# A change to a kernel

A Trainium2 kernel in raw Bass. Each change is traced through the code before it is run; then its result is given, and at the end why.

## The inputs

The reference program's inputs, by name, type and shape:

~~~text
L0_attn_X: float32 [1, 1024, 256]
L0_attn_ln_w: float32 [256]
L0_attn_ln_b: float32 [256]
L0_attn_W_in: float32 [256, 768]
L0_attn_W_out: float32 [256, 256]
L0_ffn_Wg: float32 [8, 256, 256]
L0_ffn_Wu: float32 [8, 256, 256]
L0_ffn_Wd: float32 [8, 256, 256]
L0_ffn_Ga: float32 [2, 256, 64]
L0_ffn_Gb: float32 [2, 64, 256]
L0_ffn_Ua: float32 [2, 256, 64]
L0_ffn_Ub: float32 [2, 64, 256]
L0_ffn_Da: float32 [2, 256, 64]
L0_ffn_Db: float32 [2, 64, 256]
L0_ffn_Wr: float32 [256, 8]
L0_ffn_temperature: float32 [1]
L1_attn_Wq: float32 [256, 2048]
L1_attn_Wk: float32 [256, 2048]
L1_attn_Wv: float32 [256, 2048]
L1_attn_Wb: float32 [256, 16]
L1_attn_bb: float32 [16]
L1_attn_Wg: float32 [256, 2048]
L1_attn_Wo: float32 [2048, 256]
L1_attn_qconv_w: float32 [2048, 4]
L1_attn_qconv_b: float32 [2048]
L1_attn_kconv_w: float32 [2048, 4]
L1_attn_kconv_b: float32 [2048]
L1_attn_qn_w: float32 [128]
L1_attn_qn_b: float32 [128]
L1_attn_kn_w: float32 [128]
L1_attn_kn_b: float32 [128]
L1_ffn_gate_weight: float32 [16, 256]
L1_ffn_gate_up_weights: float32 [16, 352, 256]
L1_ffn_down_weights: float32 [16, 256, 176]
L1_ffn_shared_gate_up: float32 [704, 256]
L1_ffn_shared_down: float32 [256, 352]
~~~

## The kernel

This version passes the check below. Parts that the changes do not touch are left out, as marked.

~~~python
import math
from contextlib import ExitStack
import numpy as np
import concourse.bass as bass
import concourse.mybir as mybir
F32 = mybir.dt.float32
F32R = mybir.dt.float32r
BF16 = mybir.dt.bfloat16
ALU = mybir.AluOpType
ACT = mybir.ActivationFunctionType
AX = mybir.AxisListType.X
P = 128
T = 1024
NT = T // P
D = 256
DK = D // P
HALF = 512
# ... lines 18 to 26 left out
    def sb(self, name, shape, dt=F32):
        return self.ctx.enter_context(self.nc.sbuf_tensor(f"{self.tag}_{name}", shape, dt))
    def ps(self, name, shape, dt=F32):
        return self.ctx.enter_context(self.nc.psum_tensor(f"{self.tag}_{name}", shape, dt))
    def sem(self, name):
        handle = self.ctx.enter_context(self.nc.semaphore(f"{self.tag}_{name}"))
        self.numbers.append(handle.num)
        return handle
# ... lines 35 to 41 left out
def split_small(dve, parts, src):
    dve.tensor_copy(parts[0], src)
    dve.drain()
# ... lines 45 to 61 stand in the diff
        ln_rows, inner_wb = s.sb("ln_rows", [2 * DK, P]), s.sb("inner_wb", [P, 2, DK])
        rope = s.sb("rope", [P, NT, 2, ROT // 2])
        half_scale = s.sb("half_scale", [P, 1])
        w_qk, w_swap = s.sb("w_qk", [P, DK, NGROUP, 2 * SIDE]), s.sb("w_swap", [P, DK, 2 * SIDE])
# ... lines 66 to 88 stand in the diff
        turned = [b[:, :].rearrange("p (k t) -> p k t", k=DK) for b in (ps_ctx, ps_turn, ps_ctx, ps_turn)]
        ps_table = [[ps_q[0], ps_q[1]], [ps_q[2], ps_k[0]]]
        ps_first = [[ps_k[1], ps_k[2]], [ps_k[0], ps_q[2]]]
        ps_ln = ps_k[1][:, 0:2 * DK]
        ps_v = [ps_q[0], ps_q[1], ps_k[1], ps_k[2]]
        sem = s.sem
# ... lines 95 to 99 left out
        var_ready, rstd_ready, inner_ready, x_turned, xT_ready = (
            sem(n) for n in ("var_ready", "rstd_ready", "inner_ready", "x_turned", "xT_ready"))
        shift_ready, rope_ready, table_turned, table_ready = (
# ... lines 103 to 123 stand in the diff
        SWAPPED_AFTER = {1: 2, 2: 3, 6: 4, 7: 5}
        PREPARED_AFTER = {0: 0, 1: 1, 2: 2, 3: 3, 7: 4, 8: 5}
        FIRST_STACKED = 3
        PREFETCH_AFTER = 14
        def units():
            for g in range(SLOTS_ALL * NT):
                kk = g - K_LAG
                w = kk - W_LAG
                yield (g // NT, g % NT, g if g < UNITS else None, kk if 0 <= kk < UNITS else None,
                       w // 2 if w % 2 and 0 < w < UNITS else None)
# ... lines 134 to 149 stand in the diff
                    sp.wait_ge(piece_copied, 2 * (n + 1))
                    if n >= 2:
                        sp.wait_ge(prepared, n - 1)
                    for e in range(2):
                        sp.dma_start(temps[n % 2][e:P:2, 1, :], plain_half(n)[1 - e:P:2, :]).then_inc(swapped[n % 2], 16)
# ... lines 155 to 162 left out
                sp.dma_start(w_v[:, :, :], w_in[:, :, 2 * D:3 * D]).then_inc(v_loaded, 16)
                for m in range(2):
                    for k in range(DK):
# ... lines 166 to 182 stand in the diff
                        stack_head(other)
                    if h in SWAPPED_AFTER:
                        swap(SWAPPED_AFTER[h])
                    if h == PREFETCH_AFTER:
                        prefetch(sp)
            @block.gpsimd
            def _(pool):
                one = dict(scalar1=1.0, scalar2=0.0, op0=ALU.mult, op1=ALU.add)
# ... lines 191 to 195 left out
                def rope_tables():
# ... lines 197 to 201 left out
                    cos, sin = (rope[:, :, n, :].rearrange("p c (o j) -> p c o j", o=1).to_broadcast((P, NT, P // DH, ROT // 2))
                                for n in range(2))
                    first, second = (slice(e, ROT - 1 + e, 2) for e in range(2))
                    pool.tensor_scalar(rows[0][:, :, :, first], cos, **one)
                    pool.tensor_scalar(rows[0][:, :, :, second], cos, **one)
                    pool.tensor_scalar(rows[1][:, :, :, first], sin, scalar1=-1.0, scalar2=0.0, op0=ALU.mult, op1=ALU.add)
# ... lines 208 to 216 stand in the diff
                        w, out = (q.rearrange("p (h d) -> p h d", d=DH) for q in (w_qk[:, k, 0, :], w_swap[:, k, :]))
                        first, second = (slice(e, ROT - 1 + e, 2) for e in range(2))
                        pool.tensor_scalar(out[:, :, first], w[:, :, second], **one)
                        pool.tensor_scalar(out[:, :, second], w[:, :, first], **one)
                        pool.tensor_scalar(out[:, :, ROT:DH], w[:, :, ROT:DH], **one).then_inc(w_swapped, 1)
                def prepare(n):
# ... lines 223 to 229 stand in the diff
                    pool.tensor_tensor(other, other, tables[:, 1, cols], ALU.mult)
                    pool.drain()
                    pool.tensor_tensor(plain, plain, other, ALU.add)
# ... lines 233 to 259 stand in the diff
                    out = context[:, :, h * DH:(h + 1) * DH].rearrange("p (b c) d -> p c b d", b=2)
                    weights = inv[:, h % 2, :, :].rearrange("p c (b o) -> p c b o", o=1).to_broadcast((P, 4, 2, DH))
                    pool.tensor_tensor(out, whole[:, h % 2, :, :, 0:DH], weights, ALU.mult).then_inc(normed, 1)
                pool.memset(ident[:, :], 0.0)
                pool.memset(identb[:, :], 0.0)
# ... lines 265 to 273 left out
                power(1)
                swap_weights()
# ... lines 276 to 283 stand in the diff
                    if h in PREPARED_AFTER:
                        prepare(PREPARED_AFTER[h])
                    if h >= 2:
                        weigh_ctx(h - 2)
                weigh_ctx(NH - 2)
                weigh_ctx(NH - 1)
            @block.tensor
            def _(pe):
# ... lines 292 to 298 left out
                def turn_ln():
                    pe.wait_ge(ln_loaded, 32)
                    pe.transpose(ps_ln, ln_rows[:, :], ident[0:2 * DK, 0:2 * DK]).then_inc(ln_turned, 1)
# ... lines 302 to 325 left out
                def project_values(n):
                    pe.wait_ge(v_loaded, 16)
                    if n >= 2:
                        pe.wait_ge(rotated, 1)
# ... lines 330 to 334 left out
                def project_piece(n, r):
                    first = n % 2 * HALF + r * HALF // 2
# ... lines 337 to 341 left out
                    if 2 * n + r == FIRST_TURN:
                        pe.wait_ge(max_copied, 1)
                    project(piece_ps, w_qk[:, :, 1 + n // 2, :], slice(first, first + HALF // 2)).then_inc(pieced, 1)
                def turn_max(h):
# ... lines 346 to 348 left out
                    elif h == 1:
                        pe.wait_ge(piece_copied, len(PIECE_AT))
                    elif h == 2:
# ... lines 352 to 358 stand in the diff
                    if h + 3 <= NH:
# ... lines 360 to 389 stand in the diff
                    if p == 0 and h >= 1:
                        pe.wait_ge(ctx_copied, h)
                    for odd in range(2):
                        for b in range(2):
                            j = 2 * b + odd
                            i = pe.matmul(ps_ctx[j * VW:(j + 1) * VW, :], v[:, 2 * p + odd, h, :],
                                          probs[:, (2 * w + odd) % PB, b * HALF:(b + 1) * HALF],
# ... lines 397 to 413 left out
                for n, u, g, kk, w in units():
                    if u == U_MAX and 1 <= n <= NH:
# ... lines 416 to 426 stand in the diff
                        weigh(w)
                turn_ctx(NH - 1)
            @block.scalar
            def _(act):
                def copy_table(n, half):
                    act.wait_ge(table_turned, 2 * n + half + 1)
                    act.activation(tables[:, n, half * HALF:(half + 1) * HALF], ps_table[n][half][:, :], ACT.Copy,
                                   scale=half_scale[:, 0:1]).then_inc(table_ready, 1)
                def copy_ln():
                    act.wait_ge(ln_turned, 1)
                    act.activation(inner_wb[:, :, :].rearrange("p n k -> p (n k)"), ps_ln, ACT.Copy).then_inc(ln_copied, 1)
# ... lines 438 to 444 left out
                    i.then_inc(xT_ready, 1)
                def high(half):
# ... lines 447 to 456 stand in the diff
                        act.wait_ge(v_ones, 1)
                    for c in range(2):
                        i = act.activation(v[:, 2 * n + c, :, 0:DH],
                                           ps_v[n][:, c * D:(c + 1) * D].rearrange("p (h d) -> p h d", h=NH), ACT.Copy)
                    i.then_inc(v_copied, 1)
# ... lines 462 to 465 left out
                def copy_piece(n, r):
                    act.wait_ge(pieced, 2 * n + r + 1)
                    if n < 2:
                        act.wait_ge(low_done, n + 1)
                    act.activation(plain_half(n)[:, r * HALF // 2:(r + 1) * HALF // 2], piece_ps, ACT.Copy)\
# ... lines 471 to 495 stand in the diff
                    act.dma_start(ln_rows[n * DK:(n + 1) * DK, :], rows).then_inc(ln_loaded, 16)
                copy_ln()
# ... lines 498 to 501 left out
                copy_table(1, 0)
                copy_table(1, 1)
# ... lines 504 to 515 stand in the diff
                for n in range(4):
                    copy_values(n)
# ... lines 518 to 534 stand in the diff
                    dve.wait_ge(x_loaded[j], 16)
                    tiles = slice(2 * j, 2 * j + 2)
# ... lines 537 to 551 left out
                def products(half):
                    cols = slice(half * HALF, (half + 1) * HALF)
                    if half == 0:
                        dve.wait_ge(table_ready, 4)
                    for m in range(2):
                        dve.wait_ge(projected, 2 * half + m + 1)
                        dve.tensor_tensor(temps[half][:, m, :], ps_first[half][m][:, :], tables[:, m, cols], ALU.mult)
                def rotate(half):
# ... lines 560 to 583 stand in the diff
                        dve.tensor_tensor(whole_max[h % 2][:, :], row_max[:, :, 0], row_max[:, :, 1], ALU.max)\
# ... lines 585 to 596 stand in the diff
                variance(0)
                variance(1)
# ... lines 599 to 603 left out
                norm(3)
                dve.scalar_tensor_tensor(shift[:, :], mean_var[:, :, 0], -1.0, rstd[:, :, 0], ALU.mult, ALU.mult)\
# ... lines 606 to 621 stand in the diff
class Tail:
    JOBS = 4
    def __init__(self, s, tag, ident, neg_half, x, xn, x_parts, acc, turned, second_norm=True):
        self.ident, self.neg_half, self.x, self.xn, self.parts = ident, neg_half, x, xn, x_parts
# ... lines 626 to 633 left out
        (self.first_var, self.second_var, self.first_rstd, self.second_rstd, self.taken, self.shifted, self.xn_ready,
         self.x_fixed, self.x_turned, self.high_done, self.low_done) = (s.sem(f"{tag}_{n}") for n in (
# ... lines 636 to 646 left out
    def minus_mean(self, dve, j, m):
        both = slice(2 * j, 2 * j + 2)
        return dve.scalar_tensor_tensor(self.shift[m][:, both], self.mean_var[m][:, both, 0], -1.0, self.rstd[m][:, both],
                                        ALU.mult, ALU.mult)
    def dve_first(self, dve, j, summed, count):
        dve.wait_ge(summed, count)
        self.variance(dve, j, "first", lambda c: self.acc[j][:, c, :]).then_inc(self.first_var, 1)
# ... lines 654 to 659 left out
            i = dve.scalar_tensor_tensor(self.x[:, t, :], self.acc[j][:, c, :], self.rstd["first"][:, t:t + 1],
                                         self.x[:, t, :], ALU.mult, ALU.add)
# ... lines 662 to 668 left out
    def dve_low(self, dve, j):
        cols = slice(2 * j * P, (2 * j + 2) * P)
        dve.wait_ge(self.high_done, j + 1)
        dve.tensor_tensor(self.parts[1][:, :, cols], self.turned[j], self.parts[0][:, :, cols].bitcast(F32), ALU.subtract)\
            .then_inc(self.low_done, 1)
    def power(self, pool, j, m):
        both = slice(2 * j, 2 * j + 2)
        return pool.tensor_tensor(self.rstd[m][:, both], self.var_eps[m][:, both], self.neg_half[:, 0:2], ALU.pow)
    def pool_first(self, pool, j):
        pool.wait_ge(self.first_var, j + 1)
        self.power(pool, j, "first").then_inc(self.first_rstd, 1)
# ... lines 680 to 692 left out
    def act_high(self, act, j):
        cols = slice(2 * j * P, (2 * j + 2) * P)
        act.wait_ge(self.x_turned, j + 1)
        act.activation(self.parts[0][:, :, cols], self.turned[j], ACT.Copy).then_inc(self.high_done, 1)
# ... lines 697 to 705 left out
FE = 256
FK = FE // P
# ... lines 708 to 730 left out
    dve.tensor_reduce(mask, greater, axis=AX, op=ALU.add)
    dve.drain()
    yield dve.tensor_scalar(mask, mask, float(top), None, ALU.is_lt)
def over(nc, s, name, shape):
    with Scope(nc, f"{s.tag}_raw") as under:
        raw = under.sb(name, shape)
    return raw, s.sb(f"{name}_low", shape, F32R)
def golden_block(nc, ident, neg_half, x, xn, context, x_parts, w_outs, experts_raw, weights, lora, earlier, w_dram, prefetch, used_numbers):
# ... lines 739 to 741 left out
    with Scope(nc, "gold") as s:
        with Scope(nc, "gold_first") as first:
            ctx_high, ctx_low = (first.sb(f"ctx_{n}", [P, DK, T], F32R) for n in ("high", "low"))
# ... lines 745 to 751 left out
        high = [s.sb(f"high{b}", [P, 2, DK, FE], F32R) for b in range(2)]
# ... lines 753 to 757 left out
        parts = [[s.sb(f"part{m}{b}", [P, HALF], F32R) for m in range(2)] for b in range(PART_RING)]
# ... lines 759 to 773 left out
        sem = s.sem
        ctx_turned, ctx_high_done, ctx_low_done = sem("ctx_turned"), sem("ctx_high_done"), sem("ctx_low_done")
# ... lines 776 to 788 left out
        high_done, low_dve, low_pool, used = sem("high_done"), sem("low_dve"), sem("low_pool"), sem("used")
# ... lines 790 to 798 left out
        with nc.Block() as block:
            @block.sync
            def _(sp):
                def load_expert(e, dst, done):
                    for m, W in enumerate((Wg, Wu)):
                        sp.dma_start(dst[:, m, :, :], W[e].rearrange("(k p) f -> p k f", p=P)).then_inc(done, 16)
# ... lines 805 to 819 left out
                sp.dma_start(temp[:, :], temperature.rearrange("(o n) -> o n", o=1).to_broadcast((P, 1))).then_inc(r_loaded, 16)
# ... lines 821 to 840 left out
            def _(pe):
                def turn_context(h):
                    for k in range(DK):
# ... lines 844 to 846 left out
                        i.then_inc(ctx_turned, 1)
# ... lines 848 to 860 left out
                def turn_low_rank():
                    pe.wait_ge(a_loaded, 16 * 4 * len(lora))
                    for m in range(3):
                        for k in range(FK):
                            at = (FK * m + k) * P
# ... lines 866 to 878 left out
                def score():
                    pe.wait_ge(wr_split, 1)
                    pe.wait_ge(tail0.taken, 4)
                    pe.wait_ge(tail0.low_done, 4)
                    for half in range(2):
                        cols = slice(half * HALF, (half + 1) * HALF)
# ... lines 885 to 898 left out
                def unit(v, f):
                    half, load, u = VISITS[v][0], LOAD_OF_VISIT[v], FK * v + f
                    cols = slice(half * HALF, (half + 1) * HALF)
                    if f == 0:
                        pe.wait_ge(w_split, load + 1)
                    if u == 0:
                        pe.wait_ge(tail0.low_done, 2)
                        pe.wait_ge(tail0.taken, 2)
                    for m, ps, free, done in ((0, ps_gate, gate_free, gate_done), (1, ps_up, up_free, up_done)):
# ... lines 908 to 913 left out
                        i.then_inc(done, 1)
# ... lines 915 to 972 left out
            def _(act):
                def split_high(load):
# ... lines 975 to 981 left out
                    act.activation(high[load % 2][:, :, :, :], raw_of(load)[:, :, :, :], ACT.Copy).then_inc(w_high, 1)
                def context_high(h):
                    for k in range(DK):
                        act.wait_ge(ctx_turned, 2 * h + k + 1)
                        act.activation(ctx_high[:, k, h * HALF:(h + 1) * HALF], bank[2 * h + k][:, :], ACT.Copy)\
                            .then_inc(ctx_high_done, 1)
                def copy_low_rank():
# ... lines 989 to 991 left out
                    act.activation(flat[:, HALF:768], bank[1][:, 0:768 - HALF], ACT.Copy).then_inc(a_copied, 1)
                def copy_product(n):
                    act.wait_ge(producted, n + 1)
                    act.activation(product[n][:, :, :], ps_product[n % 2], ACT.Copy).then_inc(evacuated, 1)
                def copy_rows(done, count, out):
                    for h in range(2):
                        act.wait_ge(done, count(h))
                        act.activation(w_rows[h], rows_ps[h], ACT.Copy).then_inc(out, 1)
# ... lines 1000 to 1004 left out
                def down_part(n):
# ... lines 1006 to 1009 left out
                    act.activation(w_down_high[:, c, :], w_down[:, c, :], ACT.Copy).then_inc(down_high, 1)
                def source(i):
# ... lines 1012 to 1015 left out
                    act.activation(parts[i % PART_RING][0][:, :], mids[:, tiles[i], half * HALF:(half + 1) * HALF], ACT.Copy)\
                        .then_inc(high_done, 1)
# ... lines 1018 to 1033 left out
                for v in range(len(VISITS)):
# ... lines 1035 to 1039 left out
                    if v == 3:
                        act.wait_ge(z_ready, 1)
                        act.activation(ez[:, :, :], z[:, :, :], ACT.Exp, scale=-1.0).then_inc(e_ready, 1)
                    if v == 4:
                        act.wait_ge(d_ready, 1)
                        act.activation(w[:, :, :], dist[:, :, :], ACT.Exp, scale=-1.0 / 0.1)
                        act.activation(fb[:, :, :], dist[:, :, :], ACT.Exp, scale=-1.0 / 0.3).then_inc(f_ready, 1)
# ... lines 1047 to 1084 left out
            def _(dve):
                def split_low(load):
                    dve.wait_ge(w_high, load + 1)
                    dve.tensor_tensor(low_of(load)[:, :, :, :], raw_of(load)[:, :, :, :], high[load % 2][:, :, :, :].bitcast(F32),
                                      ALU.subtract).then_inc(w_split, 1)
                def context_low(h):
                    cols = slice(h * HALF, (h + 1) * HALF)
                    for k in range(DK):
                        dve.wait_ge(ctx_high_done, 2 * h + k + 1)
                        dve.tensor_tensor(ctx_low[:, k, cols], bank[2 * h + k][:, :], ctx_high[:, k, cols].bitcast(F32),
                                          ALU.subtract).then_inc(ctx_low_done, 1)
# ... lines 1096 to 1103 left out
                def down_part(n):
                    c = slice(4 * CHUNKS[n], 4 * CHUNKS[n] + 4)
                    dve.wait_ge(down_high, n + 1)
                    dve.tensor_tensor(w_down_low[:, c, :], w_down[:, c, :], w_down_high[:, c, :].bitcast(F32),
                                      ALU.subtract).then_inc(down_split, 1)
                def source(i):
                    half = i // SRC
                    dve.wait_ge(high_done, i + 1)
                    dve.tensor_tensor(parts[i % PART_RING][1][:, :], mids[:, tiles[i], half * HALF:(half + 1) * HALF],
                                      parts[i % PART_RING][0][:, :].bitcast(F32), ALU.subtract).then_inc(low_dve, 1)
# ... lines 1114 to 1225 left out
            def _(pool):
                def add_product(n):
# ... lines 1228 to 1234 left out
                    pool.tensor_tensor(dst, dst, product[n][:, :, :], ALU.add).then_inc(added, 1)
# ... lines 1236 to 1242 left out
                def source(i):
                    half = i // SRC
                    pool.wait_ge(high_done, i + 1)
                    pool.tensor_tensor(parts[i % PART_RING][1][:, :], mids[:, tiles[i], half * HALF:(half + 1) * HALF],
                                       parts[i % PART_RING][0][:, :].bitcast(F32), ALU.subtract).then_inc(low_pool, 1)
# ... lines 1248 to 1250 left out
                pool.tensor_tensor(w_out_low[:, :, :], w_out[:, :, :], w_out_high[:, :, :].bitcast(F32), ALU.subtract).then_inc(w_out_split, 1)
# ... lines 1252 to 1280 left out
class LinearAttention:
    def __init__(self, s, ident, neg_half, w, x_parts, decay_dram, norm_row, norm_col, gated_out, early):
        self.ident, self.neg_half, self.w, self.x_parts = ident, neg_half, w, x_parts
        self.decay_dram, self.norm_row, self.norm_col, self.gated_out = decay_dram, norm_row, norm_col, gated_out
        self.wq, self.wk, self.wv, self.taps, self.wb, self.bias = early
        sb, ps, sem = s.sb, s.ps, s.sem
        self.wg = [sb(f"w_gate{b}", [P, DK, HD]) for b in range(2)]
        self.parts = {m: [sb(f"part_{m}{q}", [P, DK, n], F32R) for q in range(2)]
                      for m, n in (("q", HD), ("k", HD), ("gate", HD), ("v", 2 * HD), ("b", LH))}
        self.conv = [sb(f"conv_{m}", [P, T]) for m in "qk"]
        self.stats = [sb(f"stats_{m}", [P, NT, 6]) for m in "qk"]
        self.mean_var = [sb(f"mean_var_{m}", [P, NT, 2]) for m in "qk"]
        self.var_eps = [sb(f"var_eps_{m}", [P, NT]) for m in "qk"]
        self.rstd = [sb(f"rstd_{m}", [P, NT]) for m in "qk"]
        self.k_shift = sb("k_shift", [P, NT])
        self.normed = [sb(f"normed_{m}", [P, NT, HD]) for m in "qk"]
# ... lines 1297 to 1302 left out
        self.probs = sb("probs", [P, NT, P])
        self.state = sb("state", [P, NT, HD])
        self.upto, self.ones = self.probs[:, 0, :], self.probs[:, 1, :]
# ... lines 1306 to 1334 left out
        self.v_copied, self.v_dec_done, self.g_acted = sem("v_copied"), sem("v_dec_done"), sem("g_acted")
# ... lines 1336 to 1345 left out
        rows = self.decay_dram[n].rearrange("(c h) t -> h c t", h=LH)
# ... lines 1347 to 1377 left out
        for dram, rows in zip(self.decay_dram, self.sum_rows):
# ... lines 1379 to 1394 left out
    def pe(self, pe):
        xp, pair, tiled = self.x_parts, self.pair, self.tiled
        def project(weights, out, done):
            for half in range(2):
                cols = slice(half * HALF, (half + 1) * HALF)
# ... lines 1400 to 1480 left out
        def score(h):
            pe.wait_ge(self.q_T_done, h + 1)
            pe.wait_ge(self.k_T_done, h + 1)
            for c in range(NT):
                cols = slice(c * P, (c + 1) * P)
# ... lines 1486 to 1494 left out
        def outputs(h):
# ... lines 1496 to 1502 left out
            for c in range(NT):
                cols = slice(c * P, (c + 1) * P)
# ... lines 1505 to 1533 left out
    def act(self, act):
        def high(m, src, done):
# ... lines 1536 to 1656 left out
    def dve(self, dve):
# ... lines 1658 to 1685 left out
        def probs(h):
# ... lines 1687 to 1758 left out
    def pool(self, pool, used_numbers):
        def low(m, src, high, done, count):
            pool.wait_ge(high, count)
            pool.tensor_tensor(self.parts[m][1][:, :, :], src[:, :, :], self.parts[m][0][:, :, :].bitcast(F32), ALU.subtract)\
                .then_inc(done, 1)
# ... lines 1764 to 1850 left out
RT = NX * FX // P
# ... lines 1852 to 1862 left out
            dve.scalar_tensor_tensor(self.x[:, t, :], self.acc[j][:, c, :], self.rstd["first"][:, t:t + 1],
                                     self.x[:, t, :], ALU.mult, ALU.add)
# ... lines 1865 to 1868 left out
class TopRouter:
    def __init__(self, s, ident, gate_weight, earlier, x_parts, w_dram, space, scratch, banks, gw_ps):
        self.ident, self.gate_weight, self.earlier, self.x_parts, self.w_dram = ident, gate_weight, earlier, x_parts, w_dram
# ... lines 1872 to 1897 left out
    def pe_score(self, pe):
        pe.wait_ge(self.gw_copied, 1)
        for half in range(2):
            cols = slice(half * HALF, (half + 1) * HALF)
# ... lines 1902 to 1916 left out
        for half in range(2):
# ... lines 1918 to 1936 left out
        before = self.order[:, :, :].rearrange("p (o i) j -> p o i j", o=1).to_broadcast(shape)
        dve.wait_ge(self.scored, 1)
        dve.tensor_reduce(total, self.logits, axis=AX, op=ALU.max)
# ... lines 1940 to 1942 left out
        dve.tensor_reduce(total, w, axis=AX, op=ALU.add)
# ... lines 1944 to 1960 left out
def tile_loads(n, weights):
    shared_gu, shared_down, routed_gu, routed_down = weights
    if n >= RT:
        at = (n - RT) * P
# ... lines 1965 to 1972 left out
    for e, r, k, rows in expert_pieces(n):
# ... lines 1974 to 1976 left out
def expert_pieces(n):
    at = n * P
# ... lines 1979 to 1983 left out
def late_block(nc, ident, neg_half, x, x_parts, gated, w_o, space, router_sources, w_dram, weights, store):
    w_o_raw, w_o_low, w_o_loaded = w_o
    with Scope(nc, "late") as s:
# ... lines 1987 to 2012 left out
        sem = s.sem
        o_high, o_split = sem("o_high"), sem("o_split")
        out_high, out_low_dve, out_low_pool, out_used = (sem(f"out_{n}") for n in ("high", "low_dve", "low_pool", "used"))
        sum_high, sum_low_dve, sum_low_pool, sum_used = (sem(f"sum_{n}") for n in ("high", "low_dve", "low_pool", "used"))
# ... lines 2017 to 2022 left out
        PASSES = ((0, 4), (4, 2), (6, 2))
# ... lines 2024 to 2056 left out
        with nc.Block() as block:
# ... lines 2058 to 2088 left out
            def _(pe):
                def out_unit(p, n):
# ... lines 2091 to 2097 left out
                    first, count = PASSES[p]
# ... lines 2099 to 2103 left out
                def sum_unit(p, n):
# ... lines 2105 to 2115 left out
                    first, count = PASSES[p]
# ... lines 2117 to 2138 left out
                def glu(i, h):
                    v = AT[i, h]
                    cols, w = slice(h * HALF, (h + 1) * HALF), w_T[slot_of(i)]
# ... lines 2142 to 2449 left out
def network(nc, a, rope_table, earlier_table, out):
    gold_w = nc.dram_tensor("gold_weights", [NE, T], F32, kind="Internal").ap()
    decay_sums = [nc.dram_tensor(f"decay_sums{n}", [P, P], F32, kind="Internal").ap() for n in range(2)]
# ... lines 2453 to 2459 left out
    with Scope(nc, "net") as net:
        ident = net.sb("ident", [P, P])
# ... lines 2462 to 2464 left out
        with Scope(nc, "early") as early:
            identb = early.sb("identb", [P, P], BF16)
            norm_row = early.sb("norm_row", [P, 2, HD])
            norm_col = early.sb("norm_col", [P, 4])
            lin_wq, lin_wk = ([early.sb(f"lin_w_{m}{b}", [P, DK, HD]) for b in range(2)] for m in "qk")
# ... lines 2470 to 2492 left out
            with Scope(nc, "s0") as s:
# ... lines 2494 to 2506 left out
                attention_numbers = attention_block(
                    nc, x, xn, context, ident, identb, neg_half, xT=x_parts_raw[0], tables=x_parts_raw[1],
                    temps=[r[0][:, :, :, :].rearrange("p m k f -> p m (k f)") for r in ring],
# ... lines 2510 to 2518 left out
            with Scope(nc, "s2") as s:
# ... lines 2520 to 2522 left out
                linear_attention_block(
                    nc, lambda sp: sp.dma_start(w_o[0][:, :, :], by_tiles(a["L1_attn_Wo"])).then_inc(w_o_loaded, 16),
                    golden_numbers, ident=ident, neg_half=neg_half, w=w, x_parts=x_parts, decay_dram=decay_sums, norm_row=norm_row,
# ... lines 2526 to 2558 left out
~~~

## The check

Each version is built for the chip and then run in the instruction-level simulator with its race detector on. The run must end, and the outputs must be finite and agree with the reference within bounds. A version can fail by a data race, a semaphore race, a deadlock, NaN or inf, wrong values, a read of memory that it has not written, or a refusal by the build. The simulator fills memory that was never written with NaN and refuses most reads of bytes that still belong to an earlier tile.

## Change 1, to the kernel above

~~~diff
--- before.py
+++ after.py
@@ -45,17 +45,18 @@
     return dve.tensor_tensor(parts[1], src, parts[0].bitcast(F32), ALU.subtract)
 NH, DH = 16, 16
 ROT = DH // 2
-TERMS = 6
+TERMS = 3
 QROWS = TERMS * DH
 PB = 8
-MROWS = 3
+MROWS = 2
+SLOTS = 8
 VW = 32
 CW = DH + 1
 GROUP = 4
 NGROUP = NH // GROUP
 SIDE = GROUP * DH
-BLOCKS = ((0, 3), (1, 2), (2, 1))
-BLOCK_ROWS = [slice(at, at + n * DH) for at, n in ((0, 3), (3 * DH, 2), (5 * DH, 1))]
+BLOCK_ROWS = ((0, 2 * DH), (2 * DH, DH))
+SIDE_ROWS = P // 2
 def attention_block(nc, x, xn, context, ident, identb, neg_half, xT, tables, temps, sources, prefetch):
     x_tiles, ln_w, ln_b, w_in, rope_table = sources
     with Scope(nc, "attn") as s:
@@ -66,23 +67,25 @@
         w_v = s.sb("w_v", [P, DK, D])
         stats, mean_var = s.sb("stats", [P, NT, 6]), s.sb("mean_var", [P, NT, 2])
         var, rstd, shift = s.sb("var", [P, NT, 2]), s.sb("rstd", [P, NT, 2]), s.sb("shift", [P, NT])
-        parts = [s.sb(f"part{b}", [P, 3, T], BF16) for b in range(2)]
+        parts_raw, parts = zip(*(over(nc, s, f"part{b}", [P, 2, T]) for b in range(2)))
         v = s.sb("v", [P, NT, NH, VW])
-        stack = [s.sb(f"{m}_stack", [P, NH, T], BF16) for m in "qk"]
-        q_stack, k_stack = stack
+        q_raw, q_stack = over(nc, s, "q_stack", [P, SLOTS, HALF])
+        k_raw, k_stack = over(nc, s, "k_stack", [P, SLOTS, T])
+        minus_ones = s.sb("minus_ones", [MROWS, T])
         row_max = s.sb("row_max", [P, NT, 2])
         whole_max = [s.sb(f"whole_max{b}", [P, NT]) for b in range(2)]
-        max_rest = s.sb("max_rest", [P, NT])
-        max_tok, max_rows = s.sb("max_tok", [P, MROWS, NT], BF16), s.sb("max_rows", [MROWS * NT, P], BF16)
+        max_raw, max_tok = over(nc, s, "max_tok", [P, 2, MROWS, NT // 2])
+        max_rows = s.sb("max_rows", [MROWS * NT, P])
         probs = s.sb("probs", [P, PB, T])
         later = s.sb("later", [P, 4, HALF])
         ctx_T = [s.sb(f"ctx_T{b}", [P, HALF]) for b in range(2)]
         whole, inv = s.sb("whole", [P, 2, 4, 2, CW]), s.sb("inv", [P, 2, 4, 2])
+        fold = s.sb("fold", [P, 2, CW])
         ps_q = [s.ps(f"rows_q{b}", [P, HALF]) for b in range(3)]
         ps_k = [s.ps(f"rows_k{b}", [P, HALF]) for b in range(3)]
         ps_ctx = s.ps("ctx", [P, HALF])
         ps_turn = s.ps("turn", [P, HALF])
-        turn_max_ps = ps_turn[:, 0:64].bitcast(BF16)
+        turn_max_ps = ps_turn[0:MROWS * NT, 0:P]
         piece_ps = ps_turn[:, 0:HALF // 2]
         inner = probs[:, 0:2, :].rearrange("p a (c d) -> p (a c) d", d=D)
         rope_rows = [probs[:, 2 + n, :].rearrange("p (c d) -> p c d", c=NT) for n in range(2)]
@@ -103,21 +106,20 @@
             sem(n) for n in ("shift_ready", "rope_ready", "table_turned", "table_ready"))
         w_swapped, projected, v_projected, v_ones, v_copied = (
             sem(n) for n in ("w_swapped", "projected", "v_projected", "v_ones", "v_copied"))
-        rotated, high_done, middle_rest, middle_done, low_done = (
-            sem(n) for n in ("rotated", "high_done", "middle_rest", "middle_done", "low_done"))
+        rotated, high_done, low_done = (sem(n) for n in ("rotated", "high_done", "low_done"))
         pieced, piece_copied, prepared = (sem(n) for n in ("pieced", "piece_copied", "prepared"))
         swapped = [sem(f"swapped{half}") for half in range(2)]
-        stacked = [sem(f"stacked{b}") for b in range(8)]
+        stacked = [sem(f"stacked{b}") for b in range(SLOTS)]
         scored_q, maxed, whole_ready = sem("scored_q"), sem("maxed"), sem("whole_ready")
+        ones_ready, ones_stacked, fold_ready = sem("ones_ready"), sem("ones_stacked"), sem("fold_ready")
         max_split, max_turned, max_copied, max_stacked = (
             sem(n) for n in ("max_split", "max_turned", "max_copied", "max_stacked"))
         scored_k, exped = sem("scored_k"), sem("exped")
         summed, ctx_copied = sem("summed"), sem("ctx_copied")
-        ctx_turned, ctx_halved, ctx_done, inverted, normed = (
-            sem(n) for n in ("ctx_turned", "ctx_halved", "ctx_done", "inverted", "normed"))
+        ctx_turned, ctx_done, inverted, normed = (sem(n) for n in ("ctx_turned", "ctx_done", "inverted", "normed"))
         UNITS = NT * NH
-        K_LAG, W_LAG = 13, 2
-        U_MAX, U_CTX, U_COPY = 2, 3, 7
+        K_LAG, W_LAG = 14, 2
+        U_MAX, U_COPY, U_CTX, U_NORM = 2, 0, 3, 5
         FIRST_TURN = NT + U_MAX
         SLOTS_ALL = NH + 2
         PIECE_AT = {n: divmod(n, 2) for n in range(12)}
@@ -134,16 +136,30 @@
         def plain_half(n):
             return temps[n][:, 0, :] if n < 2 else later[:, n - 2, :]
         def stack_block(eng, h, m, block):
-            part, n = BLOCKS[block]
+            first, n = BLOCK_ROWS[block]
             at = m * SIDE + h % GROUP * DH
-            src = parts[h // GROUP % 2][at:at + DH, :, :]
-            src = src[:, 0:n, :] if m else src[:, part:part + 1, :].to_broadcast((DH, n, T))
-            eng.dma_start(stack[m][BLOCK_ROWS[block], h, :], src).then_inc(stacked[h % 8], 16)
+            src = parts_raw[h // GROUP % 2][at:at + DH, :, :]
+            for side in range(2):
+                rows = slice(side * SIDE_ROWS + first, side * SIDE_ROWS + first + n)
+                cols = slice(side * HALF, (side + 1) * HALF)
+                if m == 0 and block == 0:
+                    out, part = q_raw[rows, h % SLOTS, :], src[:, 0:1, cols].to_broadcast((DH, 2, HALF))
+                elif m == 0:
+                    out, part = q_raw[rows, h % SLOTS, :], src[:, 1, cols]
+                elif block == 0:
+                    out, part = k_raw[rows, h % SLOTS, :], src[:, :, :]
+                else:
+                    out, part = k_raw[rows, h % SLOTS, :], src[:, 0, :]
+                eng.dma_start(out, part).then_inc(stacked[h % SLOTS], 16)
+        def all_stacked(h):
+            return 16 * 4 * len(BLOCK_ROWS) * (h // SLOTS + 1)
         with nc.Block() as block:
             @block.sync
             def _(sp):
                 def stack_head(h):
-                    for n in range(len(BLOCKS)):
+                    if h >= SLOTS:
+                        sp.wait_ge(scored_k, 2 * NT * (h - SLOTS + 1))
+                    for n in range(len(BLOCK_ROWS)):
                         for m in range(2):
                             stack_block(sp, h, m, n)
                 def swap(n):
@@ -166,17 +182,25 @@
                         sp.dma_start(w_qk[:, k, 1:NGROUP, m * SIDE:(m + 1) * SIDE],
                                      w_in[:, k, m * D + SIDE:(m + 1) * D].rearrange("p (g d) -> p g d", d=SIDE))\
                             .then_inc(rest_loaded, 16)
-                for n, done in enumerate((high_done, middle_done, low_done)):
+                for n, done in enumerate((high_done, low_done)):
                     sp.wait_ge(done, 2)
                     stack_block(sp, 0, 0, n)
                 stack_head(1)
+                sp.wait_ge(ones_ready, 1)
+                for side in range(2):
+                    at = side * SIDE_ROWS + QROWS
+                    ones = minus_ones[:, :].rearrange("p (o t) -> p o t", o=1).to_broadcast((MROWS, SLOTS, T))
+                    sp.dma_start(k_raw[at:at + MROWS, :, :], ones).then_inc(ones_stacked, 16)
                 swap(0)
                 swap(1)
                 stack_head(2)
                 stack_head(3)
                 for h in range(NH):
                     sp.wait_ge(max_copied, h + 1)
-                    sp.dma_start(q_stack[QROWS:QROWS + MROWS, h, :], max_rows[:, :]).then_inc(max_stacked, 16)
+                    for side in range(2):
+                        at = side * SIDE_ROWS + QROWS
+                        sp.dma_start(q_raw[at:at + MROWS, h % SLOTS, :], max_rows[side * NT:(side + 1) * NT, :])\
+                            .then_inc(max_stacked, 16)
                     other = h + FIRST_STACKED
                     if GROUP <= other < NH:
                         sp.wait_ge(prepared, 2 * (other // GROUP))
@@ -208,9 +232,6 @@
                     pool.tensor_scalar(rows[1][:, :, :, second], sin, **one)
                     pool.drain()
                     pool.memset(half_scale[0:SIDE, :], DH ** -0.5).then_inc(rope_ready, 1)
-                def minus_ones(n):
-                    value = float(np.uint32(0xBF80BF80).view(np.float32))
-                    pool.memset(k_stack[QROWS:P, 4 * n:4 * n + 4, :].rearrange("p a b -> p (a b)").bitcast(F32), value)
                 def swap_weights():
                     pool.wait_ge(first_loaded, 32)
                     for k in range(DK):
@@ -223,7 +244,7 @@
                     group, half = 1 + n // 2, n % 2
                     cols = slice(half * HALF, (half + 1) * HALF)
                     plain, other = plain_half(n), temps[half][:, 1, :]
-                    high, middle, low = (parts[group % 2][:, q, cols] for q in range(3))
+                    high, low = (parts[group % 2][:, q, cols] for q in range(2))
                     pool.wait_ge(piece_copied, 2 * (n + 1))
                     pool.wait_ge(swapped[half], 32 * (n // 2 + 1))
                     pool.tensor_tensor(plain, plain, tables[:, 0, cols], ALU.mult)
@@ -233,27 +254,19 @@
                     pool.drain()
                     if group >= 2 and half == 0:
                         for h in range(GROUP * (group - 2), GROUP * (group - 1)):
-                            pool.wait_ge(stacked[h % 8], 16 * 2 * len(BLOCKS) * (h // 8 + 1))
+                            pool.wait_ge(stacked[h % SLOTS], all_stacked(h))
                     pool.tensor_scalar(high, plain, **one)
                     pool.drain()
-                    pool.tensor_tensor(plain, plain, high, ALU.subtract)
-                    pool.drain()
-                    pool.tensor_scalar(middle, plain, **one)
-                    pool.drain()
-                    pool.tensor_tensor(low, plain, middle, ALU.subtract).then_inc(prepared, 1)
+                    pool.tensor_tensor(low, plain, parts_raw[group % 2][:, 0, cols], ALU.subtract).then_inc(prepared, 1)
                     pool.drain()
                 def split_maxima(h):
-                    whole = whole_max[h % 2][:, :]
+                    by_half = whole_max[h % 2][:, :].rearrange("p (b c) -> p b c", b=2)
                     pool.wait_ge(whole_ready, h + 1)
                     if h >= 1:
                         pool.wait_ge(max_turned, h)
-                    pool.tensor_scalar(max_tok[:, 0, :], whole, **one)
+                    pool.tensor_scalar(max_tok[:, :, 0, :], by_half, **one)
                     pool.drain()
-                    pool.tensor_tensor(max_rest[:, :], whole, max_tok[:, 0, :], ALU.subtract)
-                    pool.drain()
-                    pool.tensor_scalar(max_tok[:, 1, :], max_rest[:, :], **one)
-                    pool.drain()
-                    pool.tensor_tensor(max_tok[:, 2, :], max_rest[:, :], max_tok[:, 1, :], ALU.subtract)\
+                    pool.tensor_tensor(max_tok[:, :, 1, :], by_half, max_raw[:, :, 0, :], ALU.subtract)\
                         .then_inc(max_split, 1)
                 def weigh_ctx(h):
                     pool.wait_ge(inverted, h + 1)
@@ -276,8 +289,8 @@
                 power(2)
                 power(3)
                 pool.drain()
-                for n in range(4):
-                    minus_ones(n)
+                halves = ident[:, :].rearrange("p (b o w) -> p b o w", b=2, o=2)
+                pool.tensor_tensor(fold[:, :, :], halves[:, :, 0, 0:CW], halves[:, :, 1, 0:CW], ALU.add).then_inc(fold_ready, 1)
                 pool.drain()
                 for h in range(NH):
                     split_maxima(h)
@@ -352,7 +365,7 @@
                         pe.wait_ge(max_copied, 2)
                     else:
                         pe.wait_ge(ctx_done, h - 2)
-                    pe.transpose(turn_max_ps[0:MROWS * NT, :], max_tok[:, :, :].rearrange("p m c -> p (m c)"), identb[:, :])\
+                    pe.transpose(turn_max_ps, max_raw[:, :, :, :].rearrange("p b m c -> p (b m c)"), ident[:, :])\
                         .then_inc(max_turned, 1)
                 def turn_ctx(h):
                     pe.wait_ge(ctx_copied, h + 1)
@@ -360,30 +373,38 @@
                         pe.wait_ge(max_copied, h + 3)
                     else:
                         pe.wait_ge(ctx_done, h)
+                    if h == 0:
+                        pe.wait_ge(fold_ready, 1)
                     for c in range(4):
-                        i = pe.transpose(ps_turn[:, c * P:(c + 1) * P], ctx_T[h % 2][:, c * P:(c + 1) * P], ident[:, :])
+                        i = pe.matmul(ps_turn[:, c * 2 * CW:(c + 1) * 2 * CW], ctx_T[h % 2][:, c * P:(c + 1) * P],
+                                      fold[:, :, :].rearrange("p b w -> p (b w)"), start=True, stop=True)
                     i.then_inc(ctx_turned, 1)
-                def score_rows_q(g, b):
-                    h, r = divmod(g, NT)
-                    if r == 0 and b == 0:
-                        pe.wait_ge(stacked[h % 8], 16 * 2 * len(BLOCKS) * (h // 8 + 1))
+                def score_rows_q(g, side):
+                    h, u = divmod(g, NT)
+                    r, half = divmod(u, 2)
+                    if u == 0 and side == 0:
+                        pe.wait_ge(stacked[h % SLOTS], all_stacked(h))
                     if g == 0:
-                        pe.wait_ge(v_copied, b + 1)
-                    n = 2 * g + b
+                        pe.wait_ge(v_copied, side + 1)
+                    n = 2 * g + side
                     if n >= 3:
                         pe.wait_ge(maxed, n - 2)
-                    pe.matmul(ps_q[n % 3][:, :], q_stack[0:QROWS, h, r * P:(r + 1) * P],
-                              k_stack[0:QROWS, h, b * HALF:(b + 1) * HALF], start=True, stop=True).then_inc(scored_q, 1)
-                def score_rows_k(kk, b):
+                    rows = slice(side * SIDE_ROWS, side * SIDE_ROWS + QROWS)
+                    pe.matmul(ps_q[n % 3][:, :], q_stack[rows, h % SLOTS, r * P:(r + 1) * P],
+                              k_stack[rows, h % SLOTS, half * HALF:(half + 1) * HALF], start=True, stop=True)\
+                        .then_inc(scored_q, 1)
+                def score_rows_k(kk, side):
                     h, t = divmod(kk, NT)
-                    if t == 0 and b == 0:
-                        pe.wait_ge(max_stacked, 16 * (h + 1))
-                    n = 2 * kk + b
+                    if t == 0 and side == 1:
+                        pe.wait_ge(max_stacked, 16 * 2 * (h + 1))
+                        if h == 0:
+                            pe.wait_ge(ones_stacked, 16 * 2)
+                    n = 2 * kk + 1 - side
                     if n >= 3:
                         pe.wait_ge(exped, n - 2)
-                    pe.matmul(ps_k[n % 3][:, :], k_stack[0:QROWS + MROWS, h, t * P:(t + 1) * P],
-                              q_stack[0:QROWS + MROWS, h, b * HALF:(b + 1) * HALF], start=True, stop=True)\
-                        .then_inc(scored_k, 1)
+                    rows = slice(side * SIDE_ROWS, side * SIDE_ROWS + QROWS + MROWS)
+                    pe.matmul(ps_k[n % 3][:, :], k_stack[rows, h % SLOTS, t * P:(t + 1) * P], q_stack[rows, h % SLOTS, :],
+                              start=True, stop=True).then_inc(scored_k, 1)
                 def weigh(w):
                     h, p = divmod(w, NT // 2)
                     pe.wait_ge(exped, 4 * (w + 1))
@@ -416,11 +437,13 @@
                         turn_max(n - 1)
                     if u == U_CTX and 3 <= n:
                         turn_ctx(n - 3)
-                    for b in range(2):
-                        if g is not None:
-                            score_rows_q(g, b)
-                        if kk is not None:
-                            score_rows_k(kk, b)
+                    if g is not None:
+                        score_rows_q(g, 0)
+                    if kk is not None:
+                        score_rows_k(kk, 1)
+                        score_rows_k(kk, 0)
+                    if g is not None:
+                        score_rows_q(g, 1)
                     if n * NT + u in PIECE_AT:
                         project_piece(*PIECE_AT[n * NT + u])
                     if w is not None:
@@ -447,10 +470,6 @@
                     cols = slice(half * HALF, (half + 1) * HALF)
                     act.wait_ge(rotated, half + 1)
                     act.activation(parts[0][:, 0, cols], temps[half][:, 0, :], ACT.Copy).then_inc(high_done, 1)
-                def middle(half):
-                    cols = slice(half * HALF, (half + 1) * HALF)
-                    act.wait_ge(middle_rest, half + 1)
-                    act.activation(parts[0][:, 1, cols], temps[half][:, 1, :], ACT.Copy).then_inc(middle_done, 1)
                 def copy_values(n):
                     act.wait_ge(v_projected, n + 1)
                     if n == 0:
@@ -471,25 +490,25 @@
                         .then_inc(piece_copied, 1)
                 def copy_max(h):
                     act.wait_ge(max_turned, h + 1)
-                    act.activation(max_rows[:, :], turn_max_ps[0:MROWS * NT, :], ACT.Copy).then_inc(max_copied, 1)
+                    act.activation(max_rows[:, :], turn_max_ps, ACT.Copy).then_inc(max_copied, 1)
                 def copy_ctx(h):
                     act.wait_ge(summed, NT // 2 * (h + 1))
                     if h >= 2:
                         act.wait_ge(ctx_turned, h - 1)
                     act.activation(ctx_T[h % 2][:, :], ps_ctx[:, :], ACT.Copy).then_inc(ctx_copied, 1)
-                def half_ctx(h):
+                def take_ctx(h):
                     act.wait_ge(ctx_turned, h + 1)
                     if h >= 2:
                         act.wait_ge(normed, h - 1)
-                    view = ps_turn[:, :].rearrange("p (c b o w) -> p c b o w", c=4, b=2, o=2)
-                    act.activation(whole[:, h % 2, :, :, :], view[:, :, :, 0, 0:CW], ACT.Copy).then_inc(ctx_halved, 1)
+                    act.activation(whole[:, h % 2, :, :, :], ps_turn[:, 0:8 * CW].rearrange("p (c b w) -> p c b w", c=4, b=2),
+                                   ACT.Copy).then_inc(ctx_done, 1)
                 def exp(kk):
                     if kk >= PB:
                         act.wait_ge(summed, (kk - PB) // 2 + 1)
-                    for b in range(2):
-                        n = 2 * kk + b
+                    for side in (1, 0):
+                        n = 2 * kk + 1 - side
                         act.wait_ge(scored_k, n + 1)
-                        act.activation(probs[:, kk % PB, b * HALF:(b + 1) * HALF], ps_k[n % 3][:, :], ACT.Exp)\
+                        act.activation(probs[:, kk % PB, side * HALF:(side + 1) * HALF], ps_k[n % 3][:, :], ACT.Exp)\
                             .then_inc(exped, 1)
                 act.dma_start(rope[:, :, :, :], rope_table).then_inc(rope_loaded, 16)
                 for n, rows in enumerate((ln_w, ln_b)):
@@ -504,12 +523,8 @@
                 copy_xT(2)
                 copy_xT(3)
                 high(0)
-                middle(0)
                 high(1)
                 act.wait_ge(high_done, 2)
-                stack_block(act, 0, 1, 2)
-                middle(1)
-                act.wait_ge(middle_done, 2)
                 stack_block(act, 0, 1, 1)
                 act.wait_ge(low_done, 2)
                 stack_block(act, 0, 1, 0)
@@ -518,17 +533,18 @@
                 for n, u, g, kk, w in units():
                     if u == U_MAX and 1 <= n <= NH:
                         copy_max(n - 1)
-                    if u == U_COPY and 2 <= n < NH + 2:
-                        copy_ctx(n - 2)
+                    if u == U_COPY and 3 <= n:
+                        copy_ctx(n - 3)
                     if kk is not None:
                         exp(kk)
                     if u == U_CTX and 3 <= n:
-                        half_ctx(n - 3)
+                        take_ctx(n - 3)
                     if n * NT + u in PIECE_AT:
                         copy_piece(*PIECE_AT[n * NT + u])
                     if n == 0:
                         norm_x(u)
-                half_ctx(NH - 1)
+                copy_ctx(NH - 1)
+                take_ctx(NH - 1)
             @block.vector
             def _(dve):
                 def variance(j):
@@ -560,24 +576,20 @@
                     dve.drain()
                     dve.tensor_tensor(temps[half][:, 0, :], temps[half][:, 0, :], temps[half][:, 1, :], ALU.add)\
                         .then_inc(rotated, 1)
-                def middle(half):
+                def low(half):
                     cols = slice(half * HALF, (half + 1) * HALF)
                     dve.wait_ge(high_done, half + 1)
-                    dve.tensor_tensor(temps[half][:, 1, :], temps[half][:, 0, :], parts[0][:, 0, cols], ALU.subtract)\
-                        .then_inc(middle_rest, 1)
-                def low(half):
-                    cols = slice(half * HALF, (half + 1) * HALF)
-                    dve.wait_ge(middle_done, half + 1)
-                    dve.tensor_tensor(parts[0][:, 2, cols], temps[half][:, 1, :], parts[0][:, 1, cols], ALU.subtract)\
+                    dve.tensor_tensor(parts[0][:, 1, cols], temps[half][:, 0, :], parts_raw[0][:, 0, cols], ALU.subtract)\
                         .then_inc(low_done, 1)
                 def row_maxima(g):
-                    h, r = divmod(g, NT)
-                    for b in range(2):
-                        n = 2 * g + b
+                    h, u = divmod(g, NT)
+                    r, half = divmod(u, 2)
+                    for side in range(2):
+                        n, tile = 2 * g + side, r + side * NT // 2
                         dve.wait_ge(scored_q, n + 1)
-                        dve.tensor_reduce(row_max[:, r, b:b + 1], ps_q[n % 3][:, :], axis=AX, op=ALU.max)\
+                        dve.tensor_reduce(row_max[:, tile, half:half + 1], ps_q[n % 3][:, :], axis=AX, op=ALU.max)\
                             .then_inc(maxed, 1)
-                    if r == NT - 1:
+                    if u == NT - 1:
                         if h >= 2:
                             dve.wait_ge(max_split, h - 1)
                         dve.drain()
@@ -585,12 +597,11 @@
                             .then_inc(whole_ready, 1)
                         dve.drain()
                 def norm_ctx(h):
-                    view = ps_turn[:, :].rearrange("p (c b o w) -> p c b o w", c=4, b=2, o=2)
-                    both = whole[:, h % 2, :, :, :]
-                    dve.wait_ge(ctx_halved, h + 1)
-                    dve.tensor_tensor(both, both, view[:, :, :, 1, 0:CW], ALU.add).then_inc(ctx_done, 1)
-                    dve.drain()
-                    dve.reciprocal(inv[:, h % 2, :, :], both[:, :, :, DH]).then_inc(inverted, 1)
+                    dve.wait_ge(ctx_done, h + 1)
+                    if h >= 2:
+                        dve.wait_ge(normed, h - 1)
+                    dve.reciprocal(inv[:, h % 2, :, :], whole[:, h % 2, :, :, DH]).then_inc(inverted, 1)
+                dve.memset(minus_ones[:, :], -1.0).then_inc(ones_ready, 1)
                 dve.memset(v[:, :, :, DH:VW].rearrange("p a b c -> p (a b) c"), 0.0)
                 dve.drain()
                 dve.memset(v[:, :, :, DH:DH + 1].rearrange("p a b c -> p (a b) c"), 1.0).then_inc(v_ones, 1)
@@ -606,16 +617,14 @@
                     .then_inc(shift_ready, 1)
                 products(0)
                 rotate(0)
-                middle(0)
                 products(1)
                 rotate(1)
                 low(0)
-                middle(1)
                 low(1)
                 for n, u, g, kk, w in units():
                     if g is not None:
                         row_maxima(g)
-                    if u == U_CTX and 3 <= n:
+                    if u == U_NORM and 3 <= n:
                         norm_ctx(n - 3)
                 norm_ctx(NH - 1)
     return s.numbers
~~~

### Trace

1. The diff, in order.
- Constants: TERMS 3, QROWS 48, MROWS 2, SLOTS 8, BLOCK_ROWS ((0,32),(32,16)), SIDE_ROWS 64.
- Buffers: `parts`, `q_stack`, `k_stack` and `max_tok` become F32R tensors with F32 `_raw` views. `minus_ones` and `fold` are new. `turn_max_ps` becomes F32 [16,128] of `ps_turn`.
- Semaphores: the two middle ones and `ctx_halved` go; `ones_ready`, `ones_stacked`, `fold_ready` come. K_LAG 14, U_COPY 0, U_NORM 5.
- Stacking: two partition sides, eight slots, reuse gated on `scored_k`; one DMA per side for ones and for maxima.
- Pool: two-part `prepare` and `split_maxima`; builds `fold`.
- PE: side-sliced scores, order q0, k1, k0, q1; `turn_ctx` is a matmul with `fold`.
- ACT: `take_ctx`, later `copy_ctx`. DVE: `low`, new `row_maxima` indexing, shorter `norm_ctx`.

2. Space in bytes per partition. Old parts 2·6144 plus stacks 2·32768 = 77824. New parts 2·8192, q 16384, k 32768, minus_ones 4096 = 69632; fold 136 and max_rows 512 are small. The total shrinks. `over` allocates the F32R twin after its raw scope closes, with equal sizes (2·1024·4 for a part), the pattern already used for the golden block.

3. Does stacking pair the right terms? q block 0 is `src[:, 0:1, cols].to_broadcast((DH, 2, HALF))` into 32 rows, so row 2d+i holds q high. k block 0 is `src[:, :, :]`, so row 2d+i holds part i. Block 1 pairs q low with k high. That gives hh, hl, lh. Side s of q holds tokens 512s to 512s+511; k holds all T on both sides. Consistent. Dropping low·low leaves a second-order error.

4. Counts on `stacked`: 2 blocks × 2 m × 2 sides = 8 DMAs, 128. `all_stacked(0)` = 16·4·2·1 = 128. Head 0: SP issues q blocks 0 and 1 (4 DMAs), ACT issues k blocks 1 and 0 (4 DMAs). Total 8. ACT's k block 1 reads high after `high_done` 2, k block 0 reads both after `low_done` 2; SP's q blocks follow the same two waits.

5. Slot reuse. Head 8 is stacked at SP h=5 after `scored_k` ≥ 16, the last k-score of head 0. That matmul follows every q-score of head 0 on PE, and the Trainium skill's TensorE page says matmuls start and complete in program order, so both readers are finished. Head 15 waits 128, the end of head 7. Can head 8's increments satisfy PE's wait for head 0? No, PE passed that wait before issuing those k-scores. Pool waits for heads 0..3 in `prepare(2)`, while head 8 needs `prepared` ≥ 4, later; heads 4..7 are likewise closed by `prepared` ≥ 6 for head 12.

6. Maxima. q-score (r, side) covers tile r+4·side, matching `tile = r + side * NT // 2`; `half` picks the k half. `by_half` splits the tiles 4+4. `max_raw` turned gives row 8b+4m+c; rows 8·side..8·side+7 flatten to m·512+c·128, exactly [2,512]. They land at partitions 48..49 and 112..113, beside -1.0 in k.
The ones are written once to all 8 slots; head data covers only rows 0..47 of each side, so they survive. `pe.wait_ge(ones_stacked, 16 * 2)` and `max_stacked` stand at side 1, which is issued first.

7. Is `max_rows` overwritten under its DMA? PE waits `max_stacked` 32(h+1) at g=8h+14 (n=h+1, u=6), before `turn_max(h+1)` at n=h+2, u=2. `copy_max(h+1)` needs that transpose. The same chain keeps two heads' DMAs from sharing an unfinished count.

8. PSUM for scores. n=2g+side takes `ps_q[n%3]` after `maxed` n-2, hence after reader n-3. k uses n=2kk+1-side, and `exp` walks sides (1,0) with the same n. `probs` columns side·512 are q tokens, as `weigh` reads them. Rows 64..113 and 0..49 form different row tiles; could both write one bank together? Neighbours use different banks, and a bank returns only after a wait on its reader. The operands start at 0 or 64, both matching, with M=128.
At first use, `ps_q[0]` and `ps_q[1]` wait `v_copied` 1 and 2. The wait covering `ps_k[1]`, `ps_k[2]` against values 2 and 3 probably lies in omitted lines. ACT copies all values before its unit loop, and `piece_copied` order printed for h==1 belongs to g=18; line 347 for h=0 is not visible. However `turn_max` is followed by SP's `max_stacked`, issued after `max_copied` 1, and `copy_max(0)` is on ACT after `copy_values(3)`. PE waits `max_stacked` before the first k-score, which closes it.

9. Context pipeline. `weigh` of head h ends at g=8h+23 (n=h+2, u=7); `copy_ctx(h)` is at n=h+3, u=0. The next head's p=0 is at n=h+3, u=1, waiting `ctx_copied` h+1: ACT reaches it one unit before. ACT's wait `summed` 4(h+1) needs exps to kk=8h+7, done at g=8h+21. No cycle.
`fold[:, b, w]` sums ident columns 64b+w and 64b+32+w, so the matmul adds both `odd` rows of each b. Output columns 34c+17b+w match `take_ctx`'s (c b w), 136 in all. All operands are F32. The four start=True groups are each complete in one call, so cleared bits harm nothing.

10. `ps_turn` sharing. At n=4: `turn_max(3)` waits `ctx_done` 1 (take_ctx(0), n=3), `turn_ctx(1)` waits `max_copied` 4. At n=16, `turn_ctx(13)` waits 16; at n=17 `turn_ctx(14)` waits `ctx_done` 14; the final one waits 15, supplied by `take_ctx(14)` inside the loop. ACT then runs copy_ctx(15), take_ctx(15). DVE no longer touches this bank.

11. Removed waits. `norm_ctx` used to follow ACT's `normed` wait through `ctx_halved`; it now has `dve.wait_ge(normed, h - 1)` itself, protecting `inv[h%2]`. `take_ctx` keeps it for `whole`. Pool reads `whole` after `inverted`, which follows `ctx_done`. For h=15, `normed` 14 comes from `weigh_ctx(13)` in Pool iteration 15, needing `take_ctx(13)` and `norm_ctx(13)` at n=16. No cycle.
The middle step is gone: `low` waits `high_done` and reads `temps[half][:, 0, :]`; `copy_piece` for n<2 still waits `low_done`. In `prepare` a drain stands between high and low, and `max_tok` has one too.

12. SP order. `ones_ready` is DVE's first printed setup memset. SP h=1: `stack_head(4)` needs `prepared` 2 from Pool iteration 1, whose swaps 0 and 1 were issued before the loop. SP h=5 needs `prepared` 4 from Pool iteration 3 and `scored_k` 16, long past. Pool iteration 2 holds `weigh_ctx(0)` until n=3, u=5, while `split_maxima(3)` is due for n=4, u=2. Progress holds.

13. Weighing: no fault appears. The riskiest new access is the overwrite of a stack slot by DMA, closed by `sp.wait_ge(scored_k, 2 * NT * (h - SLOTS + 1))`. Residual risk is a builder rule on F32R operands at partition 64, on which the Trainium skill does not say anything prohibitive. The forecast is a pass.

Verdict before the run: it passes the check (chance of passing: 83 in 100).

### Result

The version read memory that it had not written, or went out of bounds.

~~~text
RuntimeError: Attempt to read data for sbuf tensor attn_raw_part0 (id: 44) accessed memory that's potentially conflicting with
  - attn_part0_low (line 28, 
~~~

## Trying a fix

The message, cut after "(line 28, ", says that a read through `attn_raw_part0`, id 44, met bytes belonging to `attn_part0_low`. `over` makes them two tensors on one address. For head 0, `high` writes `parts[0]`, the low tensor; then `stack_block` and `low` read `parts_raw[0]`, the raw one. Step 2 trusted a pattern in which raw bytes are likely read before the low tensor is written over them. The new line with `zip(*(over(...)))` set it off. `max_tok` with `max_raw` has the same slip, and the stacks have it reversed: DMAs write `q_raw` and `k_raw`, while matmuls read `q_stack` and `k_stack`. The repair must give writer and reader one tensor. Making each raw name an F32 bitcast view of its F32R tensor does so at the allocations, and keeps the DMAs free of a dtype cast.

~~~diff
--- before.py
+++ after.py
@@ -68,12 +68,14 @@
         stats, mean_var = s.sb("stats", [P, NT, 6]), s.sb("mean_var", [P, NT, 2])
         var, rstd, shift = s.sb("var", [P, NT, 2]), s.sb("rstd", [P, NT, 2]), s.sb("shift", [P, NT])
-        parts_raw, parts = zip(*(over(nc, s, f"part{b}", [P, 2, T]) for b in range(2)))
+        parts = [s.sb(f"part{b}", [P, 2, T], F32R) for b in range(2)]
+        parts_raw = [part[:, :, :].bitcast(F32) for part in parts]
         v = s.sb("v", [P, NT, NH, VW])
-        q_raw, q_stack = over(nc, s, "q_stack", [P, SLOTS, HALF])
-        k_raw, k_stack = over(nc, s, "k_stack", [P, SLOTS, T])
+        q_stack, k_stack = s.sb("q_stack", [P, SLOTS, HALF], F32R), s.sb("k_stack", [P, SLOTS, T], F32R)
+        q_raw, k_raw = (m[:, :, :].bitcast(F32) for m in (q_stack, k_stack))
         minus_ones = s.sb("minus_ones", [MROWS, T])
         row_max = s.sb("row_max", [P, NT, 2])
         whole_max = [s.sb(f"whole_max{b}", [P, NT]) for b in range(2)]
-        max_raw, max_tok = over(nc, s, "max_tok", [P, 2, MROWS, NT // 2])
+        max_tok = s.sb("max_tok", [P, 2, MROWS, NT // 2], F32R)
+        max_raw = max_tok[:, :, :, :].bitcast(F32)
         max_rows = s.sb("max_rows", [MROWS * NT, P])
         probs = s.sb("probs", [P, PB, T])
~~~

Every pair now has one owner, so a read after a write through the other dtype meets its own tensor. Sizes, addresses per buffer, counts and waits stay as they were. Slicing a bitcast view was already done with the earlier `turn_max_ps`. The new risk is the build: it may want the bytes that F32R matmuls read to be written as F32R, whereas the DMAs write F32 views. Faults behind the first refusal are also possible. A pass is more likely than not. Chance of passing: 66 in 100.

The patched version passed the check.

The run confirms that one F32R tensor with an F32 view passes where the `over` pair did not; the build took DMA writes through the view, the forecast's risk. No chip ran it. Rows, byte widths, counts and waits stay the same, so the patch only quiets the ownership check and gives up no overlap and no part of the change. The stack and `max_tok` hunks were not tested alone. That golden-block reads come before the low write was a guess at left-out lines.

## Why change 1 failed

The check's description refuses "most reads of bytes that still belong to an earlier tile". Here the earlier name is the one read, and the message shows that this is refused too. Before the change, `parts`, the stacks and `max_tok` were each one BF16 tensor from `s.sb`, written and read under one name.

The message names the tensors but no instruction. The reader is likely DVE's `low(0)`, which needs `high_done` 1, while the first `stack_block` calls wait for 2.

On a chip the two names should be the same 4-byte words, because equal shapes are placed one after the other at one stack position, and `high_done` orders the read. So only the checker objects. This is inferred from `over`, as the lines of `Scope` are left out; not run.

The trace in hindsight. Step 2 went wrong. It saw that "`over` allocates the F32R twin after its raw scope closes" and closed on "the pattern already used for the golden block", treating two handles on one address as interchangeable views. It never asked which handle last owned the bytes at each read. Step 11 then quoted `low` waiting on `high_done` and checked only order, not that the write is to `parts` and the read from `parts_raw`. Steps 3, 5 and 6 hold on rows, counts and order, but passed over `q_raw`, `k_raw` and `max_raw` by address alone. Step 13's "no fault appears" and its forecast of a pass rest on this omission.

The printed code was enough: `over` with its closed scope, `high` writing `parts[0]`, and `low` reading `parts_raw[0]`, set against the stated refusal. The neighbouring idiom `self.parts[0][:, :, cols].bitcast(F32)` in `dve_low` also showed how one live handle is read as F32.

The patched version left counts, waits and unit indices alone and passed, so none of these hid a second fault that this check finds. Whether the stack and `max_tok` pairs would have been refused in their turn is not shown, since all were changed together.

To carry over. When a change introduces two tensor names over the same bytes, one of them from a closed scope, list for each read which name wrote last; matching addresses and correct semaphores do not satisfy a checker that tracks ownership by tensor.
